# A change to a kernel

A Trainium2 kernel in raw Bass. Each change is traced through the code before it is run; then its result is given, and at the end why.

## The inputs

From the reference program:

~~~python
kernel_name = 'mk_xattn_ffn_d1_seqx_r2_e5b600'
~~~

The reference program's inputs, by name, type and shape:

~~~text
x: float32 [16, 224, 512]
ctx_768: float32 [16, 750, 384]
mask_BxS2_bk0: bool [16, 750]
L0_xattn_W_q: float32 [512, 512]
L0_xattn_W_k: float32 [384, 512]
L0_xattn_W_v: float32 [384, 512]
L0_xattn_W_o: float32 [512, 512]
L0_xattn_b_o: float32 [512]
L0_ffn_Wr: float32 [512, 8]
L0_ffn_W1: float32 [8, 512, 2048]
L0_ffn_W2: float32 [8, 2048, 512]
~~~

## The kernel

This version passes the check below. Parts that the changes do not touch are left out, as marked.

~~~python
from contextlib import ExitStack
import concourse.bass as bass
from concourse import mybir
F32 = mybir.dt.float32
F32R = mybir.dt.float32r
I32 = mybir.dt.int32
U32 = mybir.dt.uint32
U8 = mybir.dt.uint8
ALU = mybir.AluOpType
ACT = mybir.ActivationFunctionType
AX = mybir.AxisListType
B, S, D = 16, 224, 512
SK, DC = 750, 384
H, DH = 8, 64
E, F = 8, 2048
NTOK = B * S
CAP = 1120
R = 112
NT = NTOK // R
KC = 125
NKEY = 2 * KC
DCH, CCH = D // 128, DC // 128
HP = H // 2
# ... lines 24 to 27 left out
TP = 4
# ... lines 29 to 34 left out
def f32(ap):
    return ap.bitcast(F32)
def wait_unless_first(engine, sem, value):
    if not isinstance(value, int) or value > 0:
# ... lines 39 to 42 left out
def preamble(nc, T, A):
    with ExitStack() as ctx:
        mrow = ctx.enter_context(nc.sbuf_tensor("mask_rows", [B, SK], U8))
        m01 = ctx.enter_context(nc.sbuf_tensor("mask_any", [B, 4], F32))
        flag_ps = ctx.enter_context(nc.psum_tensor("flag_ps", [128, 512], F32))
        sem = lambda n: ctx.enter_context(nc.semaphore(n))
        b_in, mask_in, cleared, ident_done = sem("b_in"), sem("mask_in"), sem("cleared"), sem("ident_done")
        flag_step, flag_sum, filled = sem("flag_step"), sem("flag_sum"), sem("filled")
        block = ctx.enter_context(nc.Block())
# ... lines 52 to 57 stand in the diff
        @block.gpsimd
        def _(pool):
            pool.memset(T["ident"][:], 0.0).then_inc(cleared, 1)
            pool.wait_ge(cleared, 1)
            pool.affine_select(out=T["ident"][:], in_=T["ident"][:], compare_op=ALU.not_equal, fill=1.0, base=0,
# ... lines 63 to 68 stand in the diff
            nc.vector.memset(T["ones"][:], 1.0).then_inc(filled, 1)
            dve.wait_ge(mask_in, 16)
            nc.vector.tensor_reduce(m01[:, 0:1], mrow[:, 0:SK - NKEY], AX.X, ALU.max).then_inc(flag_step, 1)
            nc.vector.tensor_reduce(m01[:, 1:2], mrow[:, SK - NKEY:SK], AX.X, ALU.max).then_inc(flag_step, 1)
# ... lines 73 to 77 left out
            nc.vector.tensor_copy(T["flag"][:], m01[0:1, 3:4]).then_inc(flag_step, 1)
            dve.wait_ge(flag_step, 5)
        @block.tensor
        def _(pe):
# ... lines 82 to 87 stand in the diff
                     T["zrow"][:].unsqueeze(1).to_broadcast([128, D // ZCOLS, ZCOLS])).then_inc(T["dump_cleared"], 16)
PARTS = {"wv": (0, CCH), "wq": (CCH, DCH), "wk": (CCH + DCH, CCH), "wo": (2 * CCH + DCH, DCH)}
WCH = 2 * (CCH + DCH)
def chunks_before(name):
    return PARTS[name][0] + PARTS[name][1]
PRO_ORDER = [("fx", 0), ("fx", 1), ("fx", 2), ("fx", 3), ("fc", 0), ("fc", 1), ("fc", 2), ("v", 0), ("v", 1), ("q", 0), ("k", 0)]
ITER_ORDER = [("v", 2), ("v", 3), ("q", 1), ("k", 1), ("q", 2), ("k", 2), ("q", 3), ("k", 3),
# ... lines 95 to 101 stand in the diff
HITER = sum(k in SPLIT for k, _ in ITER_ORDER)
LAST_ORDER = ITER_ORDER[:8] + ITER_ORDER[16:20] + ITER_ORDER[22:26] + ITER_ORDER[27:]
NU = 16
LT = 3
FRONT = [("fx", 0), ("fx", 1), ("fx", 2), ("fx", 3), ("fc", 0), ("fc", 1), ("fc", 2)]
def steps(nxt):
    out = [("s", 0), ("s", 1), ("v", 2), ("v", 3), ("s", 2)]
    for u in range(3, NU):
# ... lines 110 to 113 left out
        out.append(("t", u - LT))
        if u - LT - 1 >= 0:
            out.append(("o", u - LT - 1))
# ... lines 117 to 131 left out
def attention_short(nc, T, A):
    with ExitStack() as ctx:
        def sb(name, shape, dt=F32):
            return ctx.enter_context(nc.sbuf_tensor(name, shape, dt))
        def psum(name):
# ... lines 137 to 143 stand in the diff
        xT = [sb(f"xT_{k}", [128, DCH, TP * R], F32R) for k in ("hi", "lo")]
        cT = [sb(f"cT_{k}", [128, CCH, TP * KC], F32R) for k in ("hi", "lo")]
        qz = [[sb(f"q{h}_{k}", [128, 2, TP * R], F32R) for k in ("hi", "lo")] for h in range(2)]
        kT = [sb(f"k_{k}", [128, 2, TP * KC], F32R) for k in ("hi", "lo")]
        v_sb = [sb(f"v_{k}", [KC, TP, HP, 192], F32R) for k in ("hi", "lo")]
        P = sb("probs", [R, 4, 2, NKEY])
        pT = [sb(f"pT_{k}", [KC, 2, 2 * S], F32R) for k in ("hi", "lo")]
        oT = [sb(f"oT_{k}", [128, HP, TP * R], F32R) for k in ("hi", "lo")]
        x2T = sb("x2T", [128, DCH, TP * R])
        w_raw = sb("w_raw", [128, 2, D])
        idle = x2T[:].rearrange("p c r -> p (c r)")
        ring_slots = [w_raw[:, 0, :], w_raw[:, 1, :]] + [idle[:, i * D:(i + 1) * D] for i in range(DCH * TP * R // D)]
        NS = len(ring_slots)
        lgT = sb("lgT", [E, TP * R])
        nmax, ssum, rsum = sb("nmax", [R, 4, 2]), sb("ssum", [R, 4, 2]), sb("rsum", [R, 4, 2])
        st1, mv1, rs1 = sb("st1", [R, TP, 6]), sb("mv1", [R, TP, 2]), sb("rs1", [R, TP])
# ... lines 160 to 166 stand in the diff
        t_mm, pt_hi, pt_lo = sem("t_mm"), sem("pt_hi"), sem("pt_lo")
        o_mm, o_hi, o_lo = sem("o_mm"), sem("o_hi"), sem("o_lo")
        st1_done, var1, eps1, rs1_done, xn_done = sem("st1_done"), sem("var1"), sem("eps1"), sem("rs1_done"), sem("xn_done")
        st2_done, var2, eps2, rs2_done, xn2_done = sem("st2_done"), sem("var2"), sem("eps2"), sem("rs2_done"), sem("xn2_done")
        biased, lg_copied, lg_t, mbias, zeros = sem("biased"), sem("lg_copied"), sem("lg_t"), sem("mbias"), sem("zeros")
# ... lines 172 to 180 stand in the diff
        def order(nxt):
            return ITER_ORDER if nxt else LAST_ORDER
        def ring(p, nxt, kind, i):
            return PRO_ORDER.index((kind, i)) if p is None else order(nxt).index((kind, i)) + NPRO + NITER * p
        def bank(p, nxt, kind, i):
            return psJ[(PRO_ORDER.index((kind, i)) if p is None else order(nxt).index((kind, i)) + NPRO) % 2]
        def hi_count(p, nxt, kind, i):
            if p is None:
                return PRO_ORDER.index((kind, i)) + 1
            return [x for x in order(nxt) if x[0] in SPLIT].index((kind, i)) + 1 + HPRO + HITER * p
        def v_half(src, h):
            return src[0:KC, 0:D].rearrange("p (a h d) -> p a h d", h=2, d=DH)[:, :, h, :]
# ... lines 193 to 226 stand in the diff
            iteration(NPAIR - 1, False)
        @block.gpsimd
        def _(pool):
            def rstd(n, var_sem, mv, rs, e_sem, out_sem, cols):
# ... lines 231 to 233 left out
                nc.gpsimd.tensor_tensor(rs, rs, T["mhalf"][0:R, 0:cols], ALU.pow).then_inc(out_sem, 1)
            def front_ln(n):
                rstd(n, var1, mv1[:, :, 1], rs1[:, :], eps1, rs1_done, TP)
            def iteration(p, nxt):
                pool.wait_ge(xr_in, 16 * p + 16)
# ... lines 239 to 244 stand in the diff
                    if nxt and u == TP:
                        front_ln(p + 2)
# ... lines 247 to 252 stand in the diff
            iteration(NPAIR - 1, False)
        @block.scalar
        def _(act):
            def split_hi(p, nxt, kind, i):
                act.wait_ge(proj_mm, ring(p, nxt, kind, i) + 1)
# ... lines 258 to 260 left out
                elif kind == "fc":
                    nc.scalar.activation(cT[0][:, i, :], src[:, 0:TP * KC], ACT.Copy).then_inc(proj_hi, 1)
                elif kind == "v":
                    nc.scalar.activation(v_sb[0][:, i, :, 0:64], v_half(src, 0), ACT.Copy)
                    nc.scalar.activation(v_sb[0][:, i, :, 128:192], v_half(src, 1), ACT.Copy).then_inc(proj_hi, 1)
                elif kind == "q":
                    nc.scalar.activation(qz[0][0][0:64, i % 2, :], src[0:64, 0:TP * R], ACT.Copy)
                    nc.scalar.activation(qz[1][0][64:128, i % 2, :], src[64:128, 0:TP * R], ACT.Copy).then_inc(proj_hi, 1)
                else:
                    nc.scalar.activation(kT[0][:, i % 2, :], src[:, 0:TP * KC], ACT.Copy).then_inc(proj_hi, 1)
            def iteration(p, nxt):
                for kind, i in split_steps(nxt):
                    if kind in SPLIT:
                        split_hi(p, nxt, kind, i)
                    elif kind == "s":
                        act.wait_ge(masked, NU * p + i + 1)
                        for it in range(2):
                            e = nc.scalar.activation(P[:, i % 4, it, :], P[:, i % 4, it, :], ACT.Exp,
                                                     bias=nmax[:, i % 4, it:it + 1], scale=-1.0,
                                                     accum_out=ssum[:, i % 4, it:it + 1])
                        e.then_inc(exped, 1)
                    elif kind == "t":
                        act.wait_ge(t_mm, NU * p + i + 1)
                        nc.scalar.activation(pT[0][:, i % 2, :], psT[i % 2][0:KC, 0:2 * S], ACT.Copy).then_inc(pt_hi, 1)
                    elif kind == "o" and i % 2:
                        j, hp, b = i // 2, i // 4, (i // 2) % 2
                        act.wait_ge(o_mm, NU // 2 * p + j + 1)
# ... lines 288 to 291 left out
                    act.wait_ge(w_in[c % NS], 16 * (c // NS + 1))
                    nc.scalar.activation(T["w_hi"][:, c, :], ring_slots[c % NS], ACT.Copy).then_inc(w_hi, 1)
            for kind, i in PRO_ORDER:
# ... lines 295 to 301 stand in the diff
            with act.Fori(1, NPAIR - 1) as p:
                iteration(p, True)
            iteration(NPAIR - 1, False)
        @block.vector
        def _(dve):
            def split_lo(p, nxt, kind, i):
# ... lines 308 to 311 left out
                elif kind == "fc":
                    a, h, o = src[:, 0:TP * KC], cT[0][:, i, :], cT[1][:, i, :]
                elif kind == "v":
                    nc.vector.tensor_tensor(v_sb[1][:, i, :, 0:64], v_half(src, 0), f32(v_sb[0][:, i, :, 0:64]), ALU.subtract)
                    a, h, o = v_half(src, 1), v_sb[0][:, i, :, 128:192], v_sb[1][:, i, :, 128:192]
                elif kind == "q":
                    nc.vector.tensor_tensor(qz[0][1][0:64, i % 2, :], src[0:64, 0:TP * R], f32(qz[0][0][0:64, i % 2, :]), ALU.subtract)
                    a, h, o = src[64:128, 0:TP * R], qz[1][0][64:128, i % 2, :], qz[1][1][64:128, i % 2, :]
                else:
                    a, h, o = src[:, 0:TP * KC], kT[0][:, i % 2, :], kT[1][:, i % 2, :]
                nc.vector.tensor_tensor(o, a, f32(h), ALU.subtract).then_inc(proj_done, 1)
            def front_stats(n, t):
                if t == 0:
                    dve.wait_ge(x_in, 16 * n)
                s = nc.vector.bn_stats(st1[:, t, :], x_sb[:, t, :])
# ... lines 327 to 333 left out
            def front_apply(n, t):
                if t == 0:
                    dve.wait_ge(rs1_done, n)
                s = nc.vector.tensor_scalar(x_sb[:, t, :], x_sb[:, t, :], mv1[:, t, 0:1], rs1[:, t:t + 1],
                                            ALU.subtract, ALU.mult)
                if t == TP - 1:
                    s.then_inc(xn_done, 1)
            def mask_bias(n):
# ... lines 342 to 350 stand in the diff
                    dve.wait_ge(biased, TP * p + TP)
                nc.vector.tensor_tensor(xr[:, t, :], bank(p, nxt, "wo", t)[0:R, :], xr[:, t, :], ALU.add).then_inc(proj_done, 1)
                dve.wait_ge(proj_done, ring(p, nxt, "wo", t) + 1)
# ... lines 354 to 360 left out
            def iteration(p, nxt):
                for kind, i in steps(nxt):
                    if kind in SPLIT:
                        split_lo(p, nxt, kind, i)
                    elif kind == "s":
                        held(dve, passed, s_mm, NU * p + i + 1)
                        b = (i // 2) % 2
                        for it in range(2):
                            s = nc.vector.tensor_tensor_reduce(
# ... lines 370 to 380 stand in the diff
                            front_aggr(p + 2)
                        if nxt and TP + 3 <= i <= 2 * TP + 2:
                            front_apply(p + 2, i - TP - 3)
                    elif kind == "t":
# ... lines 385 to 392 stand in the diff
                        nc.vector.tensor_tensor(oT[1][:, hp, b * S:(b + 1) * S], psO[j % 2][:, 0:S],
                                                f32(oT[0][:, hp, b * S:(b + 1) * S]), ALU.subtract).then_inc(o_lo, 1)
                    elif kind == "wo":
# ... lines 396 to 402 left out
                    elif kind == "tt":
                        dve.wait_ge(proj_mm, ring(p, nxt, "tt", i) + 1)
                        src = bank(p, nxt, "tt", i)[:, 0:DCH * R].rearrange("p (c r) -> p c r", c=DCH)
                        nc.vector.tensor_copy(x2T[:, :, i * R:(i + 1) * R], src).then_inc(proj_done, 1)
                    elif kind == "lg":
                        dve.wait_ge(proj_mm, ring(p, nxt, "lg", 0) + 1)
                        src = bank(p, nxt, "lg", 0)
                        nc.vector.tensor_copy(lgT[:], src[0:E, 0:TP * R]).then_inc(lg_copied, 1)
                        dve.wait_ge(lg_t, p + 1)
# ... lines 412 to 427 stand in the diff
                for c in range(at, at + n):
                    dve.wait_ge(w_hi, c + 1)
                    nc.vector.tensor_tensor(T["w_lo"][:, c, :], ring_slots[c % NS], f32(T["w_hi"][:, c, :]),
                                            ALU.subtract).then_inc(w_lo, 1)
            for kind, i in PRO_ORDER:
                if (kind, i) in SPLIT_AT:
                    split_weight(SPLIT_AT[kind, i])
# ... lines 435 to 441 left out
        def _(pe):
# ... lines 443 to 452 left out
            wq, wk, wv, wo = w("wq"), w("wk"), w("wv"), w("wo")
            def proj(p, nxt, kind, i, n):
                at = ring(p, nxt, kind, i)
# ... lines 456 to 460 left out
                if isinstance(p, int) and p == 0 and (kind, i) == ("wo", 0):
                    pe.wait_ge(w_lo, WCH)
                if kind == "fx":
                    pe.wait_ge(xn_done, n)
                    for t in range(TP):
                        mm = nc.tensor.transpose(out[:, t * R:(t + 1) * R], x_sb[:, t, i * 128:(i + 1) * 128], ident[0:R, 0:R])
                elif kind == "fc":
                    pe.wait_ge(c_in, 32 * n)
                    for j in range(TP):
                        mm = nc.tensor.transpose(out[:, j * KC:(j + 1) * KC], c_sb[:, j, i * 128:(i + 1) * 128], ident[0:KC, 0:KC])
                elif kind == "v":
                    if i == 0:
                        pe.wait_ge(proj_done, ring(p, nxt, "fc", CCH - 1) + 1)
                    mm = product(out[0:KC, :], lambda k, c: cT[k][:, c, i * KC:(i + 1) * KC], lambda k, c: wv[k][:, c, :], CCH)
                elif kind == "q":
                    mm = product(out[:, 0:TP * R], lambda k, c: wq[k][:, c, i * 128:(i + 1) * 128], lambda k, c: xT[k][:, c, :], DCH)
                elif kind == "k":
                    mm = product(out[:, 0:TP * KC], lambda k, c: wk[k][:, c, i * 128:(i + 1) * 128], lambda k, c: cT[k][:, c, :], CCH)
                elif kind == "wo":
                    if i == 0:
                        pe.wait_ge(o_lo, NU // 2 * p + NU // 2)
# ... lines 482 to 486 left out
                else:
                    pe.wait_ge(proj_done, ring(p, nxt, "tt", TP - 1) + 1)
                    for c in range(DCH):
                        mm = nc.tensor.matmul(out[0:E, 0:TP * R], T["wr"][:, c, :], x2T[:, c, :], start=c == 0, stop=c == DCH - 1)
                mm.then_inc(proj_mm, 1)
# ... lines 492 to 496 left out
            def iteration(p, nxt):
                for kind, i in steps(nxt):
                    hp, b, h = i // 4, (i // 2) % 2, i % 2
                    if kind == "s":
                        if i == 0:
                            first = isinstance(p, int) and p == 0
                            pe.wait_ge(proj_done, (ring(None, True, "k", 0) if first else ring(p - 1, True, "k", 0)) + 1)
                        elif i % 4 == 0:
                            pe.wait_ge(proj_done, ring(p, nxt, "k", hp) + 1)
                        if i >= 2:
                            pe.wait_ge(masked, NU * p + i - 1)
                        for it in range(2):
                            at = b * S + it * R
                            mm = product(psS[i % 2][0:R, it * NKEY:(it + 1) * NKEY],
                                         lambda k, c: qz[h][k][:, hp % 2, at:at + R],
                                         lambda k, c: kT[k][:, hp % 2, b * NKEY:(b + 1) * NKEY], 1)
                        mm.then_inc(s_mm, 1)
                    elif kind == "t":
                        pe.wait_ge(normed, NU * p + i + 1)
                        if i >= 2:
                            pe.wait_ge(pt_lo, NU * p + i - 1)
                        for c in range(2):
                            for it in range(2):
                                mm = nc.tensor.transpose(psT[i % 2][0:KC, c * S + it * R:c * S + (it + 1) * R],
                                                         P[:, i % 4, it, c * KC:(c + 1) * KC], ident[0:R, 0:R])
                        mm.then_inc(t_mm, 1)
                    elif kind == "o":
                        pe.wait_ge(pt_lo, NU * p + i + 1)
                        if i == 2:
                            pe.wait_ge(proj_done, ring(p, nxt, "v", 3) + 1)
                        if i % 2 == 0 and i >= 4:
                            pe.wait_ge(o_lo, NU // 2 * p + i // 2 - 1)
                        mm = product(psO[(i // 2) % 2][:, 0:S], lambda k, c: v_sb[k][:, 2 * b + c, hp, h * DH:h * DH + 128],
# ... lines 530 to 534 left out
            for kind, i in PRO_ORDER:
                if kind == "v" and i == 0:
                    pe.wait_ge(zeros, 6)
# ... lines 538 to 543 left out
def general_order():
    out = [("xT", c, 0) for c in range(DCH)] + [("cT", c, 0) for c in range(CCH)] + [("v", j, 0) for j in range(SK // KC)]
    for h in range(H):
        out += [("q", h, 0), ("k", h, 0)]
        for it in range(2):
            out += [("s", h, it), ("pT", h, it), ("o", h, it)]
    for it in range(2):
        out += [("oT", 0, it), ("wo", 0, it), ("x2T", 0, it), ("lg", 0, it)]
    return out
def attention_general(nc, T, A):
    with ExitStack() as ctx:
        def sb(name, shape, dt=F32):
            return ctx.enter_context(nc.sbuf_tensor(f"g_{name}", shape, dt))
        def sem(name):
            return ctx.enter_context(nc.semaphore(f"g_{name}"))
        NK, HALF = SK // KC, SK // 2
        ORDER = general_order()
        w = sb("w", [128, WCH, D])
        wq, wk, wv, wo = (w[:, PARTS[name][0]:chunks_before(name), :] for name in ("wq", "wk", "wv", "wo"))
        x_sb, xr, xn2, c_sb = sb("x", [R, 2, D]), sb("xr", [R, 2, D]), sb("xn2", [R, 2, D]), sb("c", [KC, NK, DC])
        m_sb, mb, P = sb("m", [R, SK], U8), sb("mask_bias", [R, SK]), sb("probs", [R, SK])
        xT, cT = sb("xT", [128, DCH, 2 * R]), sb("cT", [128, CCH, SK])
        qT, kT, v_sb = sb("qT", [DH, 2 * R]), sb("kT", [DH, SK]), sb("v", [KC, NK, D])
        pT, o_sb, oT, x2T = sb("pT", [KC, NK, R]), sb("o", [R, 2, D]), sb("oT", [128, DCH, R]), sb("x2T", [128, DCH, R])
        nmin, ssum = sb("nmin", [R, 3]), sb("ssum", [R, 2])
        st, mv, rs = sb("st", [R, 2, 6]), sb("mv", [R, 2, 2]), sb("rs", [R, 2])
        ps = [ctx.enter_context(nc.psum_tensor(f"g_ps{i}", [128, 512], F32)) for i in range(2)]
        w_in, x_in, c_in, m_in, xr_in, out_done, xn2_out = (sem("w_in"), sem("x_in"), sem("c_in"), sem("m_in"), sem("xr_in"),
                                                            sem("out_done"), sem("xn2_out"))
        made, taken, step, masked, exped, normed = sem("made"), sem("taken"), sem("step"), sem("masked"), sem("exped"), sem("normed")
# ... lines 574 to 578 left out
        block = ctx.enter_context(nc.Block())
        @block.sync
        def _(sp):
            for name, (at, n) in PARTS.items():
                sp.dma_start(w[:, at:at + n, :], A[name].rearrange("(c p) n -> p c n", p=128)).then_inc(w_in, 16)
            clear_dump_rows(sp, T, A)
            with sp.Fori(0, B) as b:
                rows = lambda ap: ap.rearrange("(q t r) d -> q r t d", t=2, r=R)[bass.ds(b, 1)].rearrange("o r t d -> (o r) t d")
                sp.wait_ge(taken, 1 + TAKEN * b)
                sp.dma_start(x_sb[:], rows(A["x"])).then_inc(x_in, 16)
                sp.dma_start(xr[:], rows(A["x"])).then_inc(xr_in, 16)
                sp.dma_start(c_sb[:], A["ctx"].rearrange("q (c r) d -> q r c d", r=KC)[bass.ds(b, 1)]
                             .rearrange("o r c d -> (o r) c d")).then_inc(c_in, 16)
                sp.dma_start(m_sb[:], A["mask"][bass.ds(b, 1), :].partition_broadcast(R)).then_inc(m_in, 16)
                sp.wait_ge(x2_done, 2 * b + 2)
                sp.dma_start(rows(A["out"][0:NTOK, :]), xr[:]).then_inc(out_done, 16)
                sp.wait_ge(xn2_done, 2 * b + 2)
                sp.dma_start(rows(A["xn2"]), xn2[:]).then_inc(xn2_out, 16)
# ... lines 597 to 599 left out
        def _(pool):
            def rstd(n, cols, v, r):
# ... lines 602 to 604 left out
                nc.gpsimd.tensor_tensor(r, r, T["mhalf"][0:R, 0:cols], ALU.pow).then_inc(rs_done, 1)
# ... lines 606 to 610 left out
        def _(act):
            with act.Fori(0, B) as b:
                for i in range(2 * H):
                    act.wait_ge(masked, 2 * H * b + i + 1)
                    nc.scalar.activation(P[:], P[:], ACT.Exp, bias=nmin[:, 2:3], scale=-1.0, accum_out=ssum[:, 0:1]).then_inc(exped, 1)
        @block.vector
        def _(dve):
            dve.sem_inc(taken, 1)
            with dve.Fori(0, B) as b:
# ... lines 620 to 624 left out
                dve.wait_ge(m_in, 16 * b + 16)
                then(nc.vector.tensor_scalar(mb[:], m_sb[:], 1.0, BIG, ALU.subtract, ALU.mult))
                dve.wait_ge(x_in, 16 * b + 16)
                for it in range(2):
                    then(nc.vector.bn_stats(st[:, it, :], x_sb[:, it, :]))
# ... lines 630 to 632 left out
                for it in range(2):
                    nc.vector.tensor_scalar(x_sb[:, it, :], x_sb[:, it, :], mv[:, it, 0:1], rs[:, it:it + 1],
                                            ALU.subtract, ALU.mult).then_inc(xn_done, 1)
                dve.wait_ge(xr_in, 16 * b + 16)
                for it in range(2):
                    then(nc.vector.tensor_tensor(xr[:, it, :], xr[:, it, :], T["bias"][:], ALU.add))
                for n, (kind, i, it) in enumerate(ORDER):
# ... lines 640 to 645 left out
                    elif kind == "cT":
                        nc.vector.tensor_copy(cT[:, i, 0:HALF], ps[0][:, 0:HALF])
                        last = nc.vector.tensor_copy(cT[:, i, HALF:SK], ps[1][:, 0:HALF])
                    elif kind == "v":
                        last = nc.vector.tensor_copy(v_sb[:, i, :], ps[0][0:KC, :])
                    elif kind == "q":
                        last = nc.vector.tensor_copy(qT[:], ps[0][0:DH, 0:2 * R])
                    elif kind == "k":
                        nc.vector.tensor_copy(kT[:, 0:HALF], ps[0][0:DH, 0:HALF])
                        last = nc.vector.tensor_copy(kT[:, HALF:SK], ps[1][0:DH, 0:HALF])
                    elif kind == "s":
# ... lines 657 to 662 left out
                        dve.wait_ge(exped, 2 * H * b + 2 * i + it + 1)
                        nc.vector.reciprocal(ssum[:, 1:2], ssum[:, 0:1]).then_inc(normed, 1)
                        dve.wait_ge(normed, 2 * H * b + 2 * i + it + 1)
                        last = nc.vector.tensor_scalar(P[:], P[:], ssum[:, 1:2], None, ALU.mult)
                    elif kind == "pT":
                        for k in range(2):
                            last = nc.vector.tensor_copy(pT[:, k * NK // 2:(k + 1) * NK // 2, :],
                                                         ps[k][0:KC, 0:NK // 2 * R].rearrange("p (c r) -> p c r", r=R))
# ... lines 671 to 684 left out
                    else:
                        last = nc.vector.tensor_copy(T["logits"][:, :, bass.ds(2 * b + it, 1)].rearrange("p e o -> p (e o)"),
# ... lines 687 to 691 left out
        def _(pe):
# ... lines 693 to 698 left out
            with pe.Fori(0, B) as b:
                for n, (kind, i, it) in enumerate(ORDER):
# ... lines 701 to 703 left out
                    mine = slice(it * R, (it + 1) * R)
                    if kind == "xT":
                        pe.wait_ge(xn_done, 2 * b + 2)
                        for t in range(2):
                            mm = nc.tensor.transpose(ps[0][:, t * R:(t + 1) * R], x_sb[:, t, i * 128:(i + 1) * 128], ident[0:R, 0:R])
                    elif kind == "cT":
                        pe.wait_ge(c_in, 16 * b + 16)
                        for j in range(NK):
                            at = j % (NK // 2) * KC
                            mm = nc.tensor.transpose(ps[j // (NK // 2)][:, at:at + KC], c_sb[:, j, i * 128:(i + 1) * 128],
                                                     ident[0:KC, 0:KC])
                    elif kind == "v":
                        mm = product(ps[0][0:KC, :], lambda c: cT[:, c, i * KC:(i + 1) * KC], lambda c: wv[:, c, :], CCH)
                    elif kind == "q":
                        mm = product(ps[0][0:DH, 0:2 * R], lambda c: wq[:, c, i * DH:(i + 1) * DH], lambda c: xT[:, c, :], DCH)
                    elif kind == "k":
                        for k in range(2):
                            mm = product(ps[k][0:DH, 0:HALF], lambda c: wk[:, c, i * DH:(i + 1) * DH],
                                         lambda c: cT[:, c, k * HALF:(k + 1) * HALF], CCH)
# ... lines 723 to 725 left out
                    elif kind == "pT":
                        for j in range(NK):
                            at = j % (NK // 2) * R
                            mm = nc.tensor.transpose(ps[j // (NK // 2)][0:KC, at:at + R], P[:, j * KC:(j + 1) * KC], ident[0:R, 0:R])
                    elif kind == "o":
                        mm = product(ps[0][0:R, 0:DH], lambda c: pT[:, c, :], lambda c: v_sb[:, c, i * DH:(i + 1) * DH], NK)
# ... lines 732 to 754 left out
POOL_PAIRS = 4
def piece(T, k, pair, j):
    if j < 2:
        return T["w1"][k][:, 2 * j:2 * j + 2, pair * 256:(pair + 1) * 256]
    return T["w2"][k][:, 2 * pair + j - 2, :]
def staged(T, pair, j):
    s = T["stage"][:, pair % 2, j, :]
    return s.rearrange("p (c f) -> p c f", c=2) if j < 2 else s
def load_pair(sp, T, A, e, pair):
    w = A["w1"][bass.ds(e, 1)].rearrange("o (c p) f -> p (o c) f", p=128)
    sp.dma_start(T["stage"][:, pair % 2, 0:2, :].rearrange("p j (c f) -> p (j c) f", c=2),
                 w[:, :, pair * 256:(pair + 1) * 256]).then_inc(T["w_in"][pair % 2], 16)
    w = A["w2"][bass.ds(e, 1)].rearrange("o (c p) n -> p (o c) n", p=128)
    sp.dma_start(T["stage"][:, pair % 2, 2:4, :], w[:, 2 * pair:2 * pair + 2, :]).then_inc(T["w_in"][pair % 2], 16)
def split_pair_hi(act, nc, T, e, pair, j):
    act.wait_ge(T["w_in"][pair % 2], 32 * (WPAIRS // 2 * e + pair // 2 + 1))
    nc.scalar.activation(piece(T, 0, pair, j), staged(T, pair, j), ACT.Copy).then_inc(T["w_hi_done"], 1)
def split_pair_lo(engine, T, e, pair, j):
    engine.wait_ge(T["w_hi_done"], PIECES * (WPAIRS * e + pair) + j + 1)
    engine.tensor_tensor(piece(T, 1, pair, j), staged(T, pair, j), f32(piece(T, 0, pair, j)), ALU.subtract).then_inc(T["w_lo_done"], 1)
def router(nc, T, A):
    with ExitStack() as ctx:
        def sb(name, shape, dt=F32):
            return ctx.enter_context(nc.sbuf_tensor(name, shape, dt))
        def sem(name):
            return ctx.enter_context(nc.semaphore(name))
# ... lines 781 to 786 left out
        ps = ctx.enter_context(nc.psum_tensor("count_ps", [128, 512], F32))
        iotas, consts, step, shifted, exped, counted = (sem("iotas"), sem("consts"), sem("step"), sem("shifted"),
                                                        sem("exped"), sem("counted"))
        block = ctx.enter_context(nc.Block())
        @block.sync
        def _(sp):
            for pair in range(EARLY):
                load_pair(sp, T, A, 0, pair)
            sp.wait_ge(T["dump_cleared"], 16 * CAPT)
        @block.gpsimd
        def _(pool):
# ... lines 798 to 809 left out
            for pair in range(EARLY_LO):
                for j in range(PIECES):
                    split_pair_lo(nc.gpsimd, T, 0, pair, j)
        @block.vector
        def _(dve):
# ... lines 815 to 829 left out
            dve.wait_ge(exped, 1)
            then(nc.vector.tensor_reduce(red[:, 1, :], over_experts(z[:]), AX.X, ALU.add))
            then(nc.vector.reciprocal(red[:, 2, :], red[:, 1, :]))
# ... lines 833 to 860 left out
        def _(act):
            act.wait_ge(shifted, 1)
            nc.scalar.activation(z[:], z[:], ACT.Exp).then_inc(exped, 1)
            for pair in range(EARLY):
                for j in range(PIECES):
                    split_pair_hi(act, nc, T, 0, pair, j)
# ... lines 867 to 871 left out
def threshold(nc, T):
    with ExitStack() as ctx:
        def sb(name, shape, dt=F32):
            return ctx.enter_context(nc.sbuf_tensor(name, shape, dt))
        def sem(name):
            return ctx.enter_context(nc.semaphore(name))
        low, cand, bit, add_i = sb("low", [R, E], I32), sb("cand", [R, E], I32), sb("bit", [R, E], I32), sb("add_i", [R, E], I32)
        take, cnt, quota = sb("take", [R, E]), sb("tcnt", [R, E]), sb("quota", [R, E])
        ge, above, tie, before = sb("ge", [R, E, NT]), sb("above", [R, E, NT]), sb("tie", [R, E, NT]), sb("before_t", [R, E, NT])
        ps = ctx.enter_context(nc.psum_tensor("th_ps", [128, 512], F32))
# ... lines 882 to 884 left out
        block = ctx.enter_context(nc.Block())
# ... lines 886 to 924 left out
            nc.tensor.matmul(ps[0:R, 0:E * NT], T["after"][:], flat(tie[:]), start=True, stop=False)
# ... lines 926 to 938 left out
def experts(nc, T, A):
    with ExitStack() as ctx:
        def sb(name, shape, dt=F32):
            return ctx.enter_context(nc.sbuf_tensor(name, shape, dt))
        def psum(name):
            return ctx.enter_context(nc.psum_tensor(name, [128, 512], F32))
        def sem(name):
            return ctx.enter_context(nc.semaphore(name))
        w1, w2 = T["w1"], T["w2"]
        xg, xT = sb("xg", [128, BLK, D]), [sb(f"xgT_{k}", [128, DCH, BLK * 128], F32R) for k in ("hi", "lo")]
        hT = [sb(f"hT_{k}", [128, 2, BLK * 128], F32R) for k in ("hi", "lo")]
        ys = sb("ys", [128, BLK, D])
        onehot, moves = sb("onehot", [R, 2, QUART, 128], F32R), sb("moves", [R, NT, CAPT, 4], F32R)
        eq_t, before, pos_i = sb("eq_t", [R, NT, CAPT]), sb("before", [R, E, NT]), sb("pos_i", [R, 2, E, NT], I32)
# ... lines 953 to 966 left out
        block = ctx.enter_context(nc.Block())
# ... lines 968 to 976 left out
        def _(sp):
            def load(e, pair):
                sp.wait_ge(T["w_lo_done"], PIECES * (WPAIRS * e + pair - 1))
                load_pair(sp, T, A, e, pair)
            for pair in range(EARLY, WPAIRS):
                load(0, pair)
            with sp.Fori(1, E) as e:
                for pair in range(WPAIRS):
                    load(e, pair)
            sp.wait_ge(scattered, 16 * CAPT * E)
        @block.gpsimd
        def _(pool):
            def gather(k, ids, sem, value):
                held(pool, passed, sem, value)
                for t in range(BLK):
                    n = tile_rows(k, t)
                    c = TILES[k][t]
                    nc.gpsimd.indirect_dma_start(
                        out=xg[0:n, t, :], out_offset=None, in_=A["xn2"],
                        in_offset=bass.IndirectOffsetOnAxis(ap=ids[0:n, c:c + 1].bitcast(U32), axis=0)).then_inc(gathered, 16)
            def scatter(e, k):
                held(pool, passed, y_done, CAPT * e + BLK * (k + 1))
                for t in range(BLK):
                    n = tile_rows(k, t)
                    c = TILES[k][t]
                    nc.gpsimd.indirect_dma_start(
                        out=A["out"], out_offset=bass.IndirectOffsetOnAxis(ap=sid[1][0:n, c:c + 1].bitcast(U32), axis=0),
# ... lines 1004 to 1014 left out
            for pair in range(EARLY_LO, POOL_PAIRS):
                for j in range(PIECES):
                    split_pair_lo(nc.gpsimd, T, 0, pair, j)
# ... lines 1018 to 1023 left out
        def _(act):
            def split_x(n, k):
                for c in range(DCH):
                    act.wait_ge(x_mm, DCH * n + c + 1)
                    nc.scalar.activation(xT[0][:, c, 0:cols(k)], psX[c % 2][:, 0:cols(k)], ACT.Copy).then_inc(x_hi, 1)
            def expert(e, nxt):
                for k in range(NBLK):
# ... lines 1031 to 1034 left out
                        if r and (k == 0 or nxt):
                            wait_unless_first(act, y_mm, STEPS * e if k == 0 else STEPS * e + FCH * k + 2 * r[0] + 2)
                            for j in (r[1], r[1] + 1):
                                split_pair_hi(act, nc, T, e if k == 0 else e + 1, r[0], j)
# ... lines 1039 to 1047 stand in the diff
            expert(E - 1, False)
        @block.vector
        def _(dve):
            def split_x(n, k):
                for c in range(DCH):
                    dve.wait_ge(x_hi, DCH * n + c + 1)
                    nc.vector.tensor_tensor(xT[1][:, c, 0:cols(k)], psX[c % 2][:, 0:cols(k)], f32(xT[0][:, c, 0:cols(k)]),
                                            ALU.subtract).then_inc(x_lo, 1)
            def slot_moves(e):
                nc.vector.tensor_tensor(eq_t[:], T["iota_t"][:].unsqueeze(1).to_broadcast([R, NT, CAPT]),
                                        T["slot_tile"][:, bass.ds(e, 1), :].rearrange("p o t -> p (o t)").unsqueeze(2)
                                        .to_broadcast([R, NT, CAPT]), ALU.is_equal).then_inc(eq_done, 1)
                dve.wait_ge(eq_done, e + 1)
                nc.vector.tensor_tensor(moves[:], eq_t[:].unsqueeze(3).to_broadcast([R, NT, CAPT, 4]),
                                        T["vals"][:, bass.ds(e, 1), :, :].rearrange("p o t v -> p (o t) v").unsqueeze(2)
                                        .to_broadcast([R, NT, CAPT, 4]), ALU.mult).then_inc(moves_done, 1)
            def slot_onehot(e, q):
                if q >= 2:
                    dve.wait_ge(slot_mm, 4 * e + q - 1)
                nc.vector.tensor_tensor(onehot[:, q % 2], T["iota"][:].unsqueeze(1).to_broadcast([R, QUART, 128]),
                                        T["slot_row"][:, bass.ds(e, 1), q * QUART:(q + 1) * QUART]
# ... lines 1069 to 1096 left out
            def expert(e, nxt):
                for k in range(NBLK):
# ... lines 1099 to 1116 left out
                    if k < NBLK - 1 or nxt:
                        split_x(NBLK * e + k + 1, (k + 1) % NBLK)
# ... lines 1119 to 1141 left out
            dve.wait_ge(prep, 7)
            slot_moves(0)
            for q in range(4):
# ... lines 1145 to 1154 stand in the diff
            expert(E - 1, False)
        @block.tensor
        def _(pe):
# ... lines 1158 to 1217 left out
            def expert(e, nxt):
                for k in range(NBLK):
                    full = nc.values_load(T["more"][0:1, bass.ds(e * NBLK + k, 1)], engines=(mybir.EngineType.PE,), min_val=0,
# ... lines 1221 to 1226 left out
            nc.tensor.matmul(psI[0:R, 0:E * NT], T["after"][:], flat(T["keep"][:]), start=True, stop=False)
# ... lines 1228 to 1234 left out
            with pe.Fori(1, E - 1) as e:
                expert(e, True)
            expert(E - 1, False)
def persistent(nc, ctx):
# ... lines 1239 to 1244 stand in the diff
    sb = lambda name, shape, dt=F32: ctx.enter_context(nc.sbuf_tensor(name, shape, dt))
    return {
        "gate": sb("gate", [R, E, NT]), "has": sb("has", [R, E, NT]), "keep": sb("keep", [R, E, NT]),
# ... lines 1248 to 1253 left out
def expert_weights(nc, T, ctx):
    T["w1"] = [ctx.enter_context(nc.sbuf_tensor(f"w1_{k}", [128, DCH, F], F32R)) for k in ("hi", "lo")]
    T["w2"] = [ctx.enter_context(nc.sbuf_tensor(f"w2_{k}", [128, FCH, D], F32R)) for k in ("hi", "lo")]
    T["stage"] = ctx.enter_context(nc.sbuf_tensor("stage", [128, 2, PIECES, 512], F32))
    T["w_in"] = [ctx.enter_context(nc.semaphore(f"w_in{i}")) for i in range(2)]
    T["w_hi_done"], T["w_lo_done"] = (ctx.enter_context(nc.semaphore(f"w_split_{k}")) for k in ("hi", "lo"))
def flag_value(nc, T):
    return nc.values_load(T["flag"][0:1, 0:1], min_val=0, max_val=1, skip_runtime_bounds_check_because="it is a comparison's result")
def build(nc, x, ctx, mask, wq, wk, wv, wo, bo, wr, w1, w2, out):
    A = dict(x=x.rearrange("b s d -> (b s) d"), ctx=ctx, mask=mask.bitcast(U8).rearrange("(b k) -> b k", b=B), wq=wq, wk=wk, wv=wv, wo=wo,
             bo=bo, wr=wr, w1=w1, w2=w2, out=out)
    A["xn2"] = nc.dram_tensor("xn2_rows", [NTOK, D], F32, kind="Internal").ap()
    with ExitStack() as stack:
        T = persistent(nc, stack)
        T["dump_cleared"] = stack.enter_context(nc.semaphore("dump_cleared"))
        with ExitStack() as att:
            sb = lambda name, shape, dt=F32: att.enter_context(nc.sbuf_tensor(name, shape, dt))
# ... lines 1271 to 1276 stand in the diff
            with nc.Else():
                attention_general(nc, T, A)
        T |= routing(nc, stack)
        expert_weights(nc, T, stack)
        router(nc, T, A)
        with nc.If(flag_value(nc, T) == 1):
            threshold(nc, T)
        experts(nc, T, A)
_INS = ["x", "ctx_768", "mask_BxS2_bk0", "L0_xattn_W_q", "L0_xattn_W_k", "L0_xattn_W_v", "L0_xattn_W_o", "L0_xattn_b_o",
        "L0_ffn_Wr", "L0_ffn_W1", "L0_ffn_W2"]
def kernel(**inputs):
# ... lines 1288 to 1299 left out
    out = nc.dram_tensor("out_0_dram", (NTOK + NDUMP, D), _mybir.dt.float32, kind="ExternalOutput").ap()
    build(nc, *args, out)
    r = _run(nc, [arrays], core_ids=[0])
    return r.results[0]["out_0_dram"][:NTOK].reshape(B, S, D)
~~~

## The check

Each version is built for the chip and then run in the instruction-level simulator with its race detector on. The run must end, and the outputs must be finite and agree with the reference within bounds. A version can fail by a data race, a semaphore race, a deadlock, NaN or inf, wrong values, a read of memory that it has not written, or a refusal by the build. The simulator fills memory that was never written with NaN and refuses most reads of bytes that still belong to an earlier tile. The race detector takes semaphore waits and drains, with what follows from them, as order. Queue order serves between TensorE's matmuls and transposes, except in the row-tile case below; on another engine it does not order a compute instruction's write after an earlier compute instruction's read, whatever the distance. It also counts as data races, when nothing orders them, two engines on one PSUM bank and 32-partition quadrant, reads included; two matmuls from different row tiles of one tiling mode into one bank and quadrant; and two Pool instructions in which different Q7 cores both read or both write the same 16 partitions, the cores being counted from each operand's start partition. A wait on an engine's compute instruction covers its earlier compute instructions. Most reads of SBUF or PSUM bytes last written under another tensor's name are refused, padding included.

## Change 1, to the kernel above

~~~diff
--- before.py
+++ after.py
@@ -52,6 +52,7 @@
         @block.sync
         def _(sp):
             sp.dma_start(mrow[:], A["mask"]).then_inc(mask_in, 16)
+            load_front(sp, T, A, 0)
             sp.dma_start(T["bias"][:], A["bo"].rearrange("(a n) -> a n", a=1).partition_broadcast(R)).then_inc(b_in, 16)
             sp.dma_start(T["wr"][:], A["wr"].rearrange("(c p) n -> p c n", p=128)).then_inc(b_in, 16)
             sp.wait_ge(b_in, 32)
@@ -63,6 +64,7 @@
                                pattern=[[-1, 128]], channel_multiplier=1).then_inc(ident_done, 1)
             pool.memset(T["mhalf"][:], -0.5).then_inc(ident_done, 1)
             pool.memset(T["eps"][:], EPS).then_inc(ident_done, 1)
+            pool.memset(T["minus_one"][:], -1.0).then_inc(ident_done, 1)
         @block.vector
         def _(dve):
             nc.vector.memset(T["zrow"][:], 0.0).then_inc(filled, 1)
@@ -82,6 +84,13 @@
             pe.wait_ge(flag_step, 3)
             pe.wait_ge(filled, 2)
             nc.tensor.matmul(flag_ps[0:1, 0:1], m01[:, 2:3], T["ones"][0:B, 0:1], start=True, stop=True).then_inc(flag_sum, 1)
+def load_front(sp, T, A, p):
+    x = A["x"].rearrange("(q t r) d -> q r t d", t=TP, r=R)[bass.ds(p, 1)]
+    sp.dma_start(T["x_sb"][:], x.rearrange("o r t d -> (o r) t d")).then_inc(T["x_in"], 16)
+    for b in range(2):
+        c = A["ctx"].rearrange("(q b) (c r) d -> q b r c d", b=2, r=KC)[bass.ds(p, 1)]
+        sp.dma_start(T["c_sb"][:, 2 * b:2 * b + 2, :],
+                     c[:, b, :, SK // KC - 2:SK // KC, :].rearrange("o r c d -> (o r) c d")).then_inc(T["c_in"], 16)
 def clear_dump_rows(sp, T, A):
     for a in range(CAPT):
         sp.dma_start(A["out"][NTOK + a * 128:NTOK + (a + 1) * 128, :].rearrange("r (a n) -> r a n", n=ZCOLS),
@@ -95,7 +104,7 @@
               ("fx", 0), ("fx", 1), ("fx", 2), ("fx", 3), ("fc", 0), ("fc", 1), ("fc", 2), ("v", 0),
               ("wo", 0), ("wo", 1), ("wo", 2), ("wo", 3), ("v", 1), ("q", 0),
               ("tt", 0), ("tt", 1), ("tt", 2), ("tt", 3), ("k", 0), ("lg", 0)]
-SPLIT_AT = {("v", 0): "wv", ("v", 1): "wq", ("q", 0): "wk"}
+SPLIT_AT = {("fc", 0): "wv", ("fc", 2): "wq", ("v", 1): "wk"}
 NPRO, NITER = len(PRO_ORDER), len(ITER_ORDER)
 SPLIT = ("fx", "fc", "v", "q", "k")
 HPRO = NPRO
@@ -137,7 +146,7 @@
             return ctx.enter_context(nc.psum_tensor(name, [128, 512], F32))
         def sem(name):
             return ctx.enter_context(nc.semaphore(name))
-        x_sb, c_sb = sb("x_sb", [R, TP, D]), sb("c_sb", [KC, TP, DC])
+        x_sb, c_sb, x_in, c_in = T["x_sb"], T["c_sb"], T["x_in"], T["c_in"]
         m_sb, mb = sb("m_sb", [R, 2, NKEY], U8), sb("mask_bias", [R, 2, NKEY])
         xr = sb("x_res", [R, TP, D])
         xn2 = sb("xn2", [R, TP, D])
@@ -160,7 +169,7 @@
         st2, mv2, rs2 = sb("st2", [R, TP, 6]), sb("mv2", [R, TP, 2]), sb("rs2", [R, TP])
         psS, psT = [psum("psS0"), psum("psS1")], [psum("psT0"), psum("psT1")]
         psO, psJ = [psum("psO0"), psum("psO1")], [psum("psJ0"), psum("psJ1")]
-        x_in, c_in, m_in, xr_in = sem("x_in"), sem("c_in"), sem("m_in"), sem("xr_in")
+        m_in, xr_in = sem("m_in"), sem("xr_in")
         x2_out, xn2_out = sem("x2_out"), sem("xn2_out")
         proj_mm, proj_hi, proj_done = sem("proj_mm"), sem("proj_hi"), sem("proj_done")
         s_mm, masked, exped, recip, normed = sem("s_mm"), sem("masked"), sem("exped"), sem("recip"), sem("normed")
@@ -172,9 +181,6 @@
         passed = sem("passed")
         w_in, w_hi, w_lo = [sem(f"w_in{i}") for i in range(NS)], sem("w_hi_done"), sem("w_lo_done")
         rows = lambda ap, p, t=TP: ap.rearrange("(q t r) d -> q r t d", t=t, r=R)[bass.ds(p, 1)].rearrange("o r t d -> (o r) t d")
-        def c_rows(p, b):
-            v = A["ctx"].rearrange("(q b) (c r) d -> q b r c d", b=2, r=KC)[bass.ds(p, 1)]
-            return v[:, b, :, SK // KC - 2:SK // KC, :].rearrange("o r c d -> (o r) c d")
         def m_row(p, b):
             v = A["mask"].rearrange("(q b) k -> q b k", b=2)[bass.ds(p, 1)]
             return v[:, b, SK - NKEY:SK].partition_broadcast(R)
@@ -193,34 +199,30 @@
         block = ctx.enter_context(nc.Block())
         @block.sync
         def _(sp):
-            def load_front(p):
-                sp.dma_start(x_sb[:], rows(A["x"], p)).then_inc(x_in, 16)
-                for b in range(2):
-                    sp.dma_start(c_sb[:, 2 * b:2 * b + 2, :], c_rows(p, b)).then_inc(c_in, 16)
             def load_mask(p):
                 for b in range(2):
                     sp.dma_start(m_sb[:, b, :], m_row(p, b)).then_inc(m_in, 16)
             def iteration(p, nxt):
                 sp.dma_start(xr[:], rows(A["x"], p)).then_inc(xr_in, 16)
                 if nxt:
-                    sp.wait_ge(proj_mm, NPRO if isinstance(p, int) and p == 0 else ring(p - 1, True, "fc", 2) + 1)
-                    load_front(p + 1)
+                    sp.wait_ge(proj_mm, PRO_ORDER.index(("fc", CCH - 1)) + 1 if isinstance(p, int) and p == 0 else ring(p - 1, True, "fc", 2) + 1)
+                    load_front(sp, T, A, p + 1)
                     sp.wait_ge(mbias, p + 1)
                     load_mask(p + 1)
+                    if isinstance(p, int) and p == 0:
+                        clear_dump_rows(sp, T, A)
                 sp.wait_ge(proj_done, ring(p, nxt, "wo", TP - 1) + 1)
                 sp.dma_start(rows(A["out"][0:NTOK, :], p), xr[:]).then_inc(x2_out, 16)
                 sp.wait_ge(xn2_done, TP * p + TP)
                 sp.dma_start(rows(A["xn2"], p), xn2[:]).then_inc(xn2_out, 16)
                 sp.wait_ge(x2_out, 16 * p + 16)
                 held(sp, passed, xn2_out, 16 * p + 16)
-            load_front(0)
             load_mask(0)
             for name, (at, n) in PARTS.items():
                 for c in range(at, at + n):
                     if c >= NS:
                         sp.wait_ge(w_lo, c - NS + 1)
                     sp.dma_start(ring_slots[c % NS], A[name][(c - at) * 128:(c - at + 1) * 128, :]).then_inc(w_in[c % NS], 16)
-            clear_dump_rows(sp, T, A)
             iteration(0, True)
             with sp.Fori(1, NPAIR - 1) as p:
                 iteration(p, True)
@@ -239,6 +241,8 @@
                 for t in range(TP):
                     nc.gpsimd.tensor_tensor(xr[:, t, :], xr[:, t, :], T["bias"][:], ALU.add).then_inc(biased, 1)
                 for u in range(NU):
+                    pool.wait_ge(exped, NU * p + u + 1)
+                    nc.gpsimd.tensor_tensor(rsum[:, u % 4, :], ssum[:, u % 4, :], T["minus_one"][0:R, :], ALU.pow).then_inc(recip, 1)
                     pool.wait_ge(recip, NU * p + u + 1)
                     nc.gpsimd.tensor_tensor(P[:, u % 4], P[:, u % 4], rsum[:, u % 4, :].unsqueeze(2).to_broadcast([R, 2, NKEY]),
                                             ALU.mult).then_inc(normed, 1)
@@ -247,6 +251,9 @@
                 for t in range(TP):
                     rstd(TP * p + t + 1, var2, mv2[:, t, 1:2], rs2[:, t:t + 1], eps2, rs2_done, 1)
             front_ln(1)
+            for h in range(2):
+                for k in range(2):
+                    nc.gpsimd.memset(f32(qz[h][k][:]), 0.0).then_inc(zeros, 1)
             iteration(0, True)
             with pool.Fori(1, NPAIR - 1) as p:
                 iteration(p, True)
@@ -295,7 +302,7 @@
                 if (kind, i) in SPLIT_AT:
                     split_weight(SPLIT_AT[kind, i])
                 if kind == "v" and i == 0:
-                    act.wait_ge(zeros, 4)
+                    act.wait_ge(zeros, 6)
                 split_hi(None, True, kind, i)
             split_weight("wo")
             iteration(0, True)
@@ -342,9 +349,6 @@
                 dve.wait_ge(m_in, 32 * n)
                 nc.vector.tensor_scalar(mb[:], m_sb[:], 1.0, BIG, ALU.subtract, ALU.mult).then_inc(mbias, 1)
                 dve.wait_ge(mbias, n)
-            def reciprocal(p, u):
-                dve.wait_ge(exped, NU * p + u + 1)
-                nc.vector.reciprocal(rsum[:, u % 4, :], ssum[:, u % 4, :]).then_inc(recip, 1)
             def tail_stats(p, nxt, t):
                 dve.wait_ge(proj_mm, ring(p, nxt, "wo", t) + 1)
                 if t == 0:
@@ -370,11 +374,6 @@
                                 out=P[:, i % 4, it, :], in0=psS[i % 2][0:R, it * NKEY:(it + 1) * NKEY], in1=mb[:, b, :],
                                 scale=SCALE, scalar=BIG, op0=ALU.add, op1=ALU.min, accum_out=nmax[:, i % 4, it:it + 1])
                         s.then_inc(masked, 1)
-                        if 1 <= i < LT:
-                            reciprocal(p, i - 1)
-                        if i == NU - 1:
-                            reciprocal(p, i - 1)
-                            reciprocal(p, i)
                         if nxt and 1 <= i <= TP:
                             front_stats(p + 2, i - 1)
                         if nxt and i == TP + 1:
@@ -385,8 +384,6 @@
                         dve.wait_ge(pt_hi, NU * p + i + 1)
                         nc.vector.tensor_tensor(pT[1][:, i % 2, :], psT[i % 2][0:KC, 0:2 * S], f32(pT[0][:, i % 2, :]),
                                                 ALU.subtract).then_inc(pt_lo, 1)
-                        if i + LT < NU - 1:
-                            reciprocal(p, i + LT - 1)
                     elif kind == "o" and i % 2:
                         j, hp, b = i // 2, i // 4, (i // 2) % 2
                         dve.wait_ge(o_hi, NU // 2 * p + j + 1)
@@ -412,16 +409,13 @@
                         nc.vector.tensor_copy(
                             T["logits"][:, :, bass.ds(p * TP, TP)].rearrange("p e t -> p t e"),
                             src[0:R, TP * R:TP * R + TP * E].rearrange("p (t e) -> p t e", e=E)).then_inc(proj_done, 1)
-            for h, rows_ in ((0, slice(64, 128)), (1, slice(0, 64))):
-                for k in range(2):
-                    s = nc.vector.memset(f32(qz[h][k][rows_, :, :]), 0.0).then_inc(zeros, 1)
-            for k in range(2):
-                nc.vector.memset(f32(v_sb[k][:, :, :, 64:128]), 0.0).then_inc(zeros, 1)
             for t in range(TP):
                 front_stats(1, t)
             front_aggr(1)
             for t in range(TP):
                 front_apply(1, t)
+            for k in range(2):
+                nc.vector.memset(f32(v_sb[k][:, :, :, 64:128]), 0.0).then_inc(zeros, 1)
             mask_bias(1)
             def split_weight(name):
                 at, n = PARTS[name]
@@ -1039,9 +1033,10 @@
                     if k < NBLK - 1 or nxt:
                         split_x(NBLK * e + k + 1, (k + 1) % NBLK)
             for pair in range(EARLY, WPAIRS - 1):
+                if pair == POOL_PAIRS:
+                    split_x(0, 0)
                 for j in range(PIECES):
                     split_pair_hi(act, nc, T, 0, pair, j)
-            split_x(0, 0)
             expert(0, True)
             with act.Fori(1, E - 1) as e:
                 expert(e, True)
@@ -1145,10 +1140,10 @@
                 slot_onehot(0, q)
             slot_ids(0)
             dve.wait_ge(T["w_lo_done"], PIECES * POOL_PAIRS)
+            split_x(0, 0)
             for pair in range(POOL_PAIRS, WPAIRS - 1):
                 for j in range(PIECES):
                     split_pair_lo(nc.vector, T, 0, pair, j)
-            split_x(0, 0)
             expert(0, True)
             with dve.Fori(1, E - 1) as e:
                 expert(e, True)
@@ -1239,6 +1234,7 @@
     sb = lambda name, shape, dt=F32: ctx.enter_context(nc.sbuf_tensor(name, shape, dt))
     return {
         "ident": sb("ident", [128, 128]), "ones": sb("ones", [128, 1]), "mhalf": sb("mhalf", [128, TP]), "eps": sb("eps", [128, TP]),
+        "minus_one": sb("minus_one", [128, 2]),
         "flag": sb("flag", [1, 1], I32), "logits": sb("logits", [R, E, NT]),
     }
 def routing(nc, ctx):
@@ -1271,6 +1267,8 @@
             T["w_hi"], T["w_lo"] = sb("w_hi", [128, WCH, D], F32R), sb("w_lo", [128, WCH, D], F32R)
             T["bias"], T["wr"] = sb("bias", [R, D]), sb("wr", [128, DCH, E])
             T["zrow"] = sb("zrow", [128, ZCOLS])
+            T["x_sb"], T["c_sb"] = sb("x_sb", [R, TP, D]), sb("c_sb", [KC, TP, DC])
+            T["x_in"], T["c_in"] = (att.enter_context(nc.semaphore(n)) for n in ("x_in", "c_in"))
             preamble(nc, T, A)
             with nc.If(flag_value(nc, T) == 1):
                 attention_short(nc, T, A)
~~~

### Trace

**Step 1. Hunks in order.**
- Preamble SP: adds `load_front(sp, T, A, 0)`, which writes `x_sb` and `c_sb` and increments `x_in` by 16 and `c_in` by 2×16.
- Preamble Pool: fills `minus_one` with -1.0; `ident_done` gains one increment.
- `load_front` becomes a module function.
- `SPLIT_AT`: wv moves to fc0, wq to fc2, wk to v1.
- `x_sb`, `c_sb`, `x_in`, `c_in` move to the `att` stack.
- SP in the short path: front reload waits for 7 instead of NPRO = 11; `clear_dump_rows` moves into iteration 0.
- Pool: computes `rsum` by `pow` and increments `recip`; zeroes all of `qz` (4 increments of `zeros`).
- ACT waits `zeros` 6 instead of 4.
- DVE: all `reciprocal` calls and the `qz` memsets go; the `v_sb` memsets move after `front_apply`.
- Experts: ACT and DVE call `split_x(0, 0)` earlier.
- New allocations: `minus_one` [128, 2], plus the moved ones.

**Step 2. Early front load.** Could a consumer read before the data lands, or match a different increment? DVE has `dve.wait_ge(x_in, 16 * n)` with n=1, and PE has `pe.wait_ge(c_in, 32 * n)`. Both need the full count, and `c_in` 32 takes both DMAs. The handles are the same ones through `T`, so the bytes are read under the names they were written under. On the general branch no printed line waits for these DMAs. Which branch the drawn inputs take is left out, though the short path is plainly the main one.

**Step 3. Reload at `proj_mm` 7.** PRO_ORDER index of ("fc", 2) is 6, so SP waits 7. Does anything still read `x_sb` or `c_sb` then? `x_sb` feeds the fx transposes (indices 0 to 3) and the DVE front functions that precede `xn_done`; `c_sb` feeds fc (4 to 6). TensorE completes in order, so 7 covers all. The second `x_in` increments come after DVE passed 16, and the second `c_in` ones after PE's last wait for 32. No wait can be met by the wrong increments. In the middle trips the wait is the old `ring(p - 1, True, "fc", 2) + 1`.

**Step 4. Weight ring against SPLIT_AT.** `x2T` holds 4·448 = 1792 floats, so three idle slots and NS = 5. WCH is 14; wv is chunks 0–2, wq 3–6, wk 7–9, wo 10–13. SP's chunk c waits `w_lo` c-4. ACT and DVE split wv before fc0: loaded unconditionally. wq at fc2 needs chunk 6, which needs `w_lo` 2, given by wv. wk at v1 needs chunk 9, which needs `w_lo` 5, given inside wq. wo needs chunk 13, which needs 9. No cycle. v0 needs 3, q0 needs 7 and k0 needs 10, all produced by earlier steps. PE's waits sit in lines 456 to 460, left out; even a wait keyed on `SPLIT_AT` at fc0 or fc2 would be met, because both split engines do the weight before that step's projection.

**Step 5. Zeros.** Pool gives 4, DVE 2, total 6. ACT waits 6 before v0 and PE likewise, so neither can be met by a subset. ACT's `qz` writes come at q0, after the wait; DVE's low parts follow ACT's increment. Could the move stall? Pool's `front_ln(1)` waits `var1` from DVE; DVE's apply waits `rs1_done`, which precedes Pool's memsets. DVE's memsets wait for nothing further. Both finish. Full 128-partition zeroing covers the old halves, and the data halves are written later.

**Step 6. Pool reciprocal, operands and RAW.** `nc.gpsimd.tensor_tensor(rsum[:, u % 4, :], ssum[:, u % 4, :], T["minus_one"][0:R, :], ALU.pow)`: three [112, 2] SBUF operands starting at partition 0; `pow` on this engine already serves `rstd`. The Trainium skill warns that consecutive Pool instructions are no barrier between cores, but equal start partitions give each core its own rows, and `pool.wait_ge(recip, NU * p + u + 1)` orders the multiply. `minus_one` is written in the preamble as `eps` is; the tail of that block has no printed wait beyond the block's end.

**Step 7. Pool reciprocal, WAR.** At u=4 `rsum` slot 0 is rewritten; the multiply of u=0 read it. What orders them besides the queue? Pool waits `exped` 5; ACT's exp 4 waits `masked` 5; DVE's s 4 follows DVE's t 0 in `steps`, which waits `pt_hi` 1, from `t_mm` 1, from PE's wait on `normed` 1. That is the very multiply. The same chain orders ACT's rewrite of `ssum` after the `pow` read. Across iterations, s 0 of p+1 follows t 12 to t 15 of p, so slots 0 to 3 are covered; the last trip is alike.

**Step 8. Waits removed with `reciprocal`.** DVE lost its `exped` waits. Did they order DVE's own later writes after its earlier reads, such as `mb`? Its rewrite is not inside the printed s branch; after s 15 DVE still waits `pt_hi` for t 13 to 15, and t 15 depends on `normed` 16, thus `exped` 16 and `masked` 16. The same order remains. `P` and `nmax` slots follow the t chain.

**Step 9. Pool stalls.** At u=4 Pool runs `front_ln(p + 2)`, waiting for DVE's aggregation at s 5. Before s 5 DVE needs at most t 1, thus `normed` 2, already given. It progresses.

**Step 10. Dump rows.** `clear_dump_rows` runs once, for integer p=0 with nxt; the router still waits `16 * CAPT`. The count agrees; the general path keeps its own call. `zrow` is filled in the preamble.

**Step 11. Experts.** Does the earlier `split_x(0, 0)` close a cycle? ACT reaches pair 4 after hi-splitting pairs up to 3, so Pool's splits through pair 3 can finish, and DVE's `PIECES * POOL_PAIRS` = 16 is met. DVE has already done `slot_ids(0)`, so the gather's ids exist. ACT and DVE then alternate over psX for c=0..3. SP's load of pair 4 needs `w_lo_done` 12, pair 5 needs 16, pair 6 needs 20, which DVE gives afterward. Nothing in `split_x` needs pairs 4 or later. The value of EARLY is left out; two stage slots imply at most 4. Pool's gather order is left out too, but its printed dependencies are satisfied.

**Step 12. Space.** Short path by bytes: persistent 1584, weights 57344, bias and wr 2176, fronts 14336, and the rest to 210516 without `zrow`. `zrow` is at most 2048: 212564, under about 208 KiB; padding small tensors to 32 bytes adds about 210 more. It fits; the net growth is only `minus_one`.

**Step 13. Weighing.** No step found a fault. The riskiest new access is Pool's rewrite of `rsum`, closed by `pool.wait_ge(exped, NU * p + u + 1)` through the t chain. Remaining doubt lies in unseen lines (general branch, PE's weight waits). The forecast is a pass.

Verdict before the run: it passes the check (chance of passing: 83 in 100).

### Result

The version passed the check.

## Why change 1 passed

A near version failed with a data race:

~~~text
RaceCondition: Serialization hazard (Pool instruction with Q7 core 4 writing SBUF partitions 64-79 then Pool instruction with Q7 core 0 writing SBUF partitions 64-79): the earlier instruction is Pool instruction #13 and engine Pool is only synchronized with Pool instructions through #12 when the current instruction issues; two Q7 cores both reading, or both writing, the same 16 SBUF partitions at the same time can corrupt data and hang the Pool engine (seen on trn2 hardware). Make the Pool engine wait for the earlier instruction's completion before it issues the current one.
Earlier instruction:
[cut]
~~~

From that version to this one:

~~~diff
--- before.py
+++ after.py
@@ -252,7 +252,7 @@
                     rstd(TP * p + t + 1, var2, mv2[:, t, 1:2], rs2[:, t:t + 1], eps2, rs2_done, 1)
             front_ln(1)
-            for h, others in ((0, slice(64, 128)), (1, slice(0, 64))):
+            for h in range(2):
                 for k in range(2):
-                    nc.gpsimd.memset(f32(qz[h][k][others, :, :]), 0.0).then_inc(zeros, 1)
+                    nc.gpsimd.memset(f32(qz[h][k][:]), 0.0).then_inc(zeros, 1)
             iteration(0, True)
             with pool.Fori(1, NPAIR - 1) as p:
~~~

The easiest place to break was Pool's new zeroing of `qz`, issued straight after `front_ln(1)`. No Pool wait is printed between that helper's last instruction, the `ALU.pow` that increments `rs1_done`, and the first memset.

The rule comes from the message and from the core count that the check states: two Pool instructions in which different Q7 cores write the same 16 partitions need a wait between them, with cores counted from each operand's start partition.

The near version began with `qz[0][k][64:128]`. There core 0 writes partitions 64-79. The `pow` writes `rs1` from partition 0 over 112 rows, so its core 4 writes the same 64-79. That matches the message's core 4 then core 0. The pair is likely this `pow` and the first memset, since the message as printed does not name the lines.

`nc.gpsimd.memset(f32(qz[h][k][:]), 0.0)` starts at partition 0. Each core then keeps its own 16 partitions in both instructions, and no wait is needed. The Trainium skill's GPSIMD page also says a core starts its next instruction while other cores may still be writing the last one.

Whole-tile zeroing now covers the halves that ACT fills as well. `act.wait_ge(zeros, 6)` before `v` 0 orders those writes, 4 increments from Pool and 2 from DVE.

On a chip. No chip run of this version is shown, and a pass in the simulator leaves that open.

The trace in hindsight. The forecast was right, but no step closed the risk the near version shows. Step 5 took the full-partition memset only as coverage of "the old halves", without asking which core writes which partitions after `front_ln(1)`. Step 6 used the deciding idea, "equal start partitions give each core its own rows", only for the `pow` and the multiply. Step 13 ranked the `rsum` rewrite as riskiest instead.

Step 11 is too loose in "two stage slots imply at most 4": the router loads `range(EARLY)` unguarded into `pair % 2`, so two slots allow at most 2.

Steps 7 and 9 lean on `steps` lines partly left out, and steps 4 and 11 on unseen PE, EARLY and gather lines. The pass settles those for the branch that ran. Which branch that was is not printed, so the general branch's doubt stays open.

To carry over. When work moves onto Pool, compare each new operand's start partition with those of the earlier Pool instructions not yet waited for: where the starts differ and both instructions read, or both write, the same 16 partitions, look for a wait or an explicit drain that covers the earlier instruction.
